# A change to a kernel

A Trainium2 kernel in raw Bass. Each change is traced through the code before it is run; then its result is given, and at the end why.

## The inputs

From the reference program:

~~~python
kernel_name = 'mk_flamingo_gated_d2_seqx_r4_555cb6'
~~~

The reference program's inputs, by name, type and shape:

~~~text
x: float32 [1, 2048, 256]
ctx_768: float32 [1, 1601, 192]
g_xattn: float32 [2]
g_ffn: float32 [2]
L0_xattn_Wq: float32 [256, 256]
L0_xattn_bq: float32 [256]
L0_xattn_Wkv: float32 [512, 192]
L0_xattn_bkv: float32 [512]
L0_xattn_Wo: float32 [256, 256]
L0_xattn_bo: float32 [256]
L0_ffn_gate_w: float32 [8, 256]
L0_ffn_shared_gate: float32 [512, 256]
L0_ffn_shared_up: float32 [512, 256]
L0_ffn_shared_down: float32 [256, 512]
L0_ffn_r_gate: float32 [8, 512, 256]
L0_ffn_r_up: float32 [8, 512, 256]
L0_ffn_r_down: float32 [8, 256, 512]
L1_xattn_Wq: float32 [256, 256]
L1_xattn_bq: float32 [256]
L1_xattn_Wk: float32 [192, 256]
L1_xattn_bk: float32 [256]
L1_xattn_Wv: float32 [192, 256]
L1_xattn_bv: float32 [256]
L1_xattn_W1: float32 [256, 512]
L1_xattn_b1: float32 [512]
L1_xattn_W2: float32 [512, 256]
L1_xattn_b2: float32 [256]
L1_ffn_Wg: float32 [256, 8]
L1_ffn_bg: float32 [8]
L1_ffn_W1: float32 [8, 256, 512]
L1_ffn_b1: float32 [8, 512]
L1_ffn_W2: float32 [8, 512, 256]
L1_ffn_b2: float32 [8, 256]
L1_ffn_gamma: float32 [256]
L1_ffn_beta: float32 [256]
~~~

## The kernel

This version passes the check below. Parts that the changes do not touch are left out, as marked.

~~~python
from contextlib import ExitStack
import concourse.bass as bass
from concourse import mybir
F32 = mybir.dt.float32
BF16 = mybir.dt.bfloat16
I32 = mybir.dt.int32
U32 = mybir.dt.uint32
ALU = mybir.AluOpType
ACT = mybir.ActivationFunctionType
AX = mybir.AxisListType
P = 128
S, D = 2048, 256
M, C = 1601, 192
H, DH = 16, 16
F, E = 512, 8
EPS = 1e-5
SCALE = 1.0 / DH ** 0.5
NT = S // P
KD = D // P
NC = -(-M // P)
MP = NC * P
CH = C // 2
QB = 512
NB = S // QB
TB = QB // P
HG = 4
NG = H // HG
KB = MP // 4
KLAST = M - 3 * KB
VW = 32
ROWS = 6 * DH
SHIFT = 3
STEPS = NG * NC * 2
# ... lines 34 to 39 left out
RUNS = [(0, 0, 0, 3), (3, 0, 1, 2), (5, 0, 2, 1)]
NL = 2 * (S // P) // 4
class Layer:
    def __init__(self, n):
# ... lines 44 to 52 stand in the diff
    ctx = ExitStack()
    with ctx:
        def sb(name, shape, dt=F32):
            return ctx.enter_context(nc.sbuf_tensor(name, shape, dt))
        layers = [Layer(0), Layer(1)]
        k_img = [nc.dram_tensor(f"k_img{l}", [3, DH, H, MP], BF16).ap() for l in range(2)]
        q_img = [nc.dram_tensor(f"q_img{l}", [3, DH, H, S], BF16).ap() for l in range(2)]
        shift_dram = [nc.dram_tensor(f"shift{l}", [SHIFT, H, S], BF16).ap() for l in range(2)]
        list_x = [nc.dram_tensor(f"list_x{l.n}", [(l.tiles + 1) * P, D], F32).ap() for l in layers]
        list_y = [nc.dram_tensor(f"list_y{l.n}", [l.tiles * P, D], F32).ap() for l in layers]
        x = sb("x", [P, NT, D])
        xn = sb("xn", [P, NT, D])
# ... lines 65 to 67 left out
        below = sb("below", [P, P])
        ones = sb("ones", [P, P])
# ... lines 70 to 73 left out
        tops = sb("tops", [1, 4])
        unsafe = sb("unsafe", [P, 1], I32)
        iota8 = sb("iota8", [P, E])
        iota_tile = sb("iota_tile", [P, 48])
        gates = sb("gates", [P, 4])
        tgate = sb("tgate", [P, 4])
# ... lines 80 to 84 left out
        w1 = sb("w1", [P, KD, 2 * D])
        b1 = sb("b1", [P, 4])
        w2 = sb("w2", [P, 4, D])
        b2 = sb("b2", [P, 2, D])
        rw = sb("rw", [P, KD, E])
        rb = sb("rb", [P, E])
        stats = sb("stats", [P, 2 * TB, 6])
        mv = sb("mv", [P, 2 * TB, 2])
        var_e = sb("var_e", [P, 2 * TB])
        var_h = sb("var_h", [P, 2 * TB])
        half_bits = sb("half_bits", [P, 2 * TB], I32)
        root_bits = sb("root_bits", [P, 2 * TB], I32)
        rstd = root_bits[:, :].bitcast(F32)
        newton = sb("newton", [P, 2 * TB])
        arena = sb("arena", [P, 28160])
        work = sb("work", [P, 5632])
        def view(region, at, shape, dt=F32):
            n = 1
            for s in shape:
                n *= s
            words = n if dt != BF16 else n // 2
            v = region[:, at:at + words]
            if dt != F32:
                v = v.bitcast(dt)
            if len(shape) == 2:
                v = v.rearrange("p (a b) -> p a b", b=shape[1])
            elif len(shape) == 3:
                v = v.rearrange("p (a b c) -> p a b c", b=shape[1], c=shape[2])
            return v, at + words
        k2, at = view(arena, 0, [H, MP], BF16)
        v_aug, at = view(arena, at, [NC, H, VW])
        q2, at = view(arena, at, [H, QB], BF16)
        probs, _ = view(arena, at, [2, HG, QB])
        xnT = [None, None]
        full = [None, None]
        for i in range(2):
            xnT[i], at = view(arena, at, [KD, QB])
            full[i], at = view(arena, at, [KD, QB])
        part = [[None] * 3, [None] * 3]
        at = 0
        for i in range(2):
            for j in range(3):
                part[i][j], at = view(work, at, [KD, QB], BF16)
        rest, at = view(work, at, [KD, QB])
        squares, at = view(work, at, [2, KD, QB], BF16)
        at = 0
        top_neg = work[:, 0:NT]
        max_full = work[0:NT, NT:NT + P]
        max_rest = work[0:NT, NT + P:NT + 2 * P]
        max_parts = [work[0:NT, NT + (4 + i) * P // 2:NT + (5 + i) * P // 2].bitcast(BF16) for i in range(SHIFT)]
        pv_sb, at = view(work, at, [QB])
        sums, at = view(work, at, [QB])
        o_norm, at = view(work, at, [2, QB])
        oT, at = view(work, at, [KD, QB])
        hidT, at = view(work, at, [4, QB])
        y_tmp, at = view(work, at, [2 * D])
        w_gate, at = view(arena, 0, [E + 1, KD, F])
        w_up, at = view(arena, at, [E + 1, KD, F])
        w_down, at = view(arena, at, [E + 1, 4, D])
        eb1, at1 = view(arena, (E + 1) * KD * F, [E, F])
        eb2, at1 = view(arena, at1, [E, D])
        got = [view(arena, H * MP // 2 + NC * H * VW + i * NT * D, [NT, D])[0] for i in range(2)]
        at = 0
# ... lines 148 to 160 left out
        at = 2 * KD * QB
# ... lines 162 to 168 left out
        rest1, _ = view(work, KD * QB, [KD, KB])
        squares1, _ = view(arena, (E + 1) * (2 * KD * F + 4 * D), [KD, KB], BF16)
        TS = 2 * NT
# ... lines 172 to 176 left out
        oh = sb("oh", [P, TS, E])
# ... lines 178 to 182 left out
        slotf = sb("slotf", [P, TS])
        slot = sb("slot", [P, TS], U32)
        tilef = sb("tilef", [P, 48])
# ... lines 186 to 188 left out
        ps = ctx.enter_context(nc.psum_tensor("ps", [P, 8, 512], F32))
        sems = {}
        def sem(name):
            if name not in sems:
                sems[name] = nc.alloc_semaphore(name)
            return sems[name]
# ... lines 195 to 198 left out
        class Chain:
            def __init__(self, eng, name):
                self.eng, self.sem, self.n = eng, sem(name), 0
            def __call__(self, ins):
                self.n += 1
                ins.then_inc(self.sem, 1)
# ... lines 205 to 241 left out
        def load_k2(eng, l, g, done):
            rows = k_img[l].rearrange("j d h s -> (j d) h s")
            for i, kj, _, n in RUNS:
                eng.dma_start(k2[i * DH:(i + n) * DH, HG * g:HG * g + HG, :],
                              rows[kj * DH:(kj + n) * DH, HG * g:HG * g + HG, :]).then_inc(done, 16)
# ... lines 247 to 272 left out
        def consts_dve():
# ... lines 274 to 277 left out
            nc.vector.memset(ones[:, :], 1.0).then_inc(s_set, 1)
# ... lines 279 to 292 left out
        def norm_rows(step, src, dst, n=TB):
# ... lines 294 to 310 left out
            for t in range(n):
                last = nc.vector.tensor_scalar(dst(t), src(t), mv[:, t, 0:1], rstd[:, t:t + 1], ALU.subtract,
                                               ALU.mult)
            return last
        def attention(L):
            l = L.n
            s_w, s_xn, s_rs, s_m1p = sem(f"attn_weights{l}"), sem(f"xn{l}"), sem(f"rest{l}"), sem(f"mid_parts{l}")
# ... lines 318 to 320 left out
            s_po = [sem(f"parts_stored{l}_{i}") for i in range(2)]
# ... lines 322 to 324 left out
            s_k2, s_q2 = [sem(f"k2_in{l}_{g}") for g in range(NG)], [sem(f"q2_in{l}_{g}") for g in range(NG)]
# ... lines 326 to 328 left out
            items += [("q", b) for b in range(NB)]
            width = lambda n: KB if items[n][0] == "k" else QB
            def load_q2(eng, at, g, done=None):
                cols = bass.ds(at, QB)
# ... lines 333 to 339 left out
            with nc.Block() as block:
                @block.sync
                def _(sp):
                    def store(n):
# ... lines 344 to 346 left out
                        store_parts(sp, (k_img if kind == "k" else q_img)[l], [part[n % 2][j][:, :, 0:w] for j in range(3)],
                                    slice(b * w, (b + 1) * w), kind == "q", s_po[n % 2])
                    if l == 0:
                        src = a["x"].rearrange("o (t p) d -> p (o t) d", p=P)
                        def load_x(b):
                            sp.dma_start(x[:, b * TB:(b + 1) * TB, :], src[:, b * TB:(b + 1) * TB, :]).then_inc(s_x[b], 16)
# ... lines 353 to 355 left out
                        for i, cols in enumerate([slice(0, 2 * KB), slice(2 * KB, M)]):
# ... lines 357 to 363 left out
                        for i, name in enumerate(["g_xattn", "g_ffn"]):
# ... lines 365 to 370 left out
                        spread_ones(sp, s_k2[0])
                    if L.mlp:
                        sp.dma_start(w1[:, :, :], a["w1"].rearrange("(k p) n -> p k n", p=P)).then_inc(s_w, 16)
                        sp.dma_start(b1[:, :], a["b1"]).then_inc(s_w, 16)
                        sp.dma_start(w2[:, :, :], a["w2"].rearrange("(k p) n -> p k n", p=P)).then_inc(s_w, 16)
                    else:
                        sp.dma_start(w2[:, 0:KD, :], a["wo"].rearrange("(k p) n -> p k n", p=P)).then_inc(s_w, 16)
# ... lines 378 to 381 left out
                    if l == 0:
                        for i in range(2):
                            sp.wait_ge(s_po[i], 96)
                        load_k2(sp, 0, 0, s_k2[0])
                        sp.wait_ge(s_sz, 32)
                    store(Q0)
                    store(Q0 + 1)
                    sp.wait_ge(s_po[0], 24 * Q0 + 48)
                    load_q2(sp, 0, 0)
                    store(Q0 + 2)
# ... lines 392 to 400 stand in the diff
                    def turned(b):
                        act.wait_ge(s_xt, b + 1)
                        nc.scalar.activation(xnT[b % 2], ps[:, 0:2, :], ACT.Copy).then_inc(s_xtc, 1)
                    def item(n):
                        kind, b = items[n]
                        w = width(n)
                        if n >= 2:
                            act.wait_ge(s_sp, n - 1)
                            act.wait_ge(s_sq, n - 1)
                            act.wait_ge(s_po[n % 2], 48 * (n // 2))
                        for k in range(KD):
                            act.wait_ge(s_pr, KD * n + k + 1)
                            src = ps[:, 4 + 2 * (n % 2) + k, 0:w]
                            if kind == "k":
                                nc.scalar.activation(full[n % 2][:, k, 0:w], src, ACT.Copy).then_inc(s_full, 1)
                                nc.scalar.activation(part[n % 2][0][:, k, 0:w], src, ACT.Copy).then_inc(s_hi, 1)
                            else:
                                nc.scalar.activation(full[n % 2][:, k, 0:w], src, ACT.Identity,
                                                     bias=bqs[:, k:k + 1], scale=SCALE).then_inc(s_full, 1)
                                nc.scalar.activation(part[n % 2][0][:, k, 0:w], src, ACT.Identity,
                                                     bias=bqs[:, k:k + 1], scale=SCALE).then_inc(s_hi, 1)
# ... lines 422 to 425 left out
                    if l == 0:
# ... lines 427 to 432 left out
                        nc.scalar.activation(bqs[:, :], bq[:, :], ACT.Copy, scale=SCALE).then_inc(s_bqs, 1)
# ... lines 434 to 438 left out
                    else:
                        act.wait_ge(s_wq[l], 48)
                        nc.scalar.activation(bqs[:, :], bq[:, :], ACT.Copy, scale=SCALE).then_inc(s_bqs, 1)
# ... lines 442 to 447 left out
                    turned(3)
                    item(Q0 + 2)
                    item(Q0 + 3)
                    if l == 0:
# ... lines 452 to 457 stand in the diff
                        if l == 0:
                            pe.wait_ge(s_xn, b // 2 + 1)
                        if b:
                            pe.wait_ge(s_xtc, b)
                        for t in range(TB):
                            for k in range(KD):
                                last = nc.tensor.transpose(ps[:, k, t * P:(t + 1) * P],
                                                           xn[:, b * TB + t, k * P:(k + 1) * P], ident[:, :])
# ... lines 466 to 528 left out
                    if l == 0:
                        pe.wait_ge(s_xtc, NB)
# ... lines 531 to 588 left out
                def _(pool):
# ... lines 590 to 592 left out
                    for n in range(len(items)):
# ... lines 594 to 596 left out
                        nc.gpsimd.tensor_tensor(squares[:, n % 2, :, 0:width(n)], full[n % 2][:, :, 0:width(n)],
                                                full[n % 2][:, :, 0:width(n)], ALU.mult).then_inc(s_sq, 1)
# ... lines 599 to 606 left out
            def keys_in(eng, groups):
                for g in groups:
                    if l == 0:
                        eng.wait_ge(s_k2[g], 48 if g else 64)
                    elif g == 0:
                        eng.wait_ge(s_kin[1], 16 * (3 * NG + 1))
            with nc.Block() as block:
# ... lines 614 to 616 left out
                def _(sp):
                    with asked(sp):
                        for i in range(2):
                            sp.wait_ge(s_po[i], 24 * Q0 + 96)
# ... lines 621 to 641 left out
                        sp.wait_ge(s_re, 16 * 4 * NG)
                @block.tensor
                def _(pe):
                    with asked(pe):
                        keys_in(pe, range(NG))
                        def head(h, first):
                            pe.wait_ge(s_hq, 48 if first else h * 48 + 48)
                            for t in range(NT):
                                bank = 4 * (t % 2)
                                if t >= 2:
                                    pe.wait_ge(s_mm, t - 1 if first else h * NT + t - 1)
# ... lines 653 to 658 left out
                            pe.wait_ge(s_mm, NT if first else h * NT + NT)
                            nc.tensor.transpose(ps[0:NT, 0, 0:P], top_neg, ident[:, :]).then_inc(s_mt, 1)
# ... lines 661 to 665 left out
                def _(dve):
                    with asked(dve):
                        def head(h, first):
                            for t in range(NT):
                                dve.wait_ge(s_ms, t + 1 if first else h * NT + t + 1)
# ... lines 671 to 673 left out
                            nc.vector.tensor_copy(max_full, ps[0:NT, 0, 0:P]).then_inc(s_mc, 1)
# ... lines 675 to 697 left out
            with nc.Block() as block:
                @block.tensor
                def _(pe):
# ... lines 701 to 717 left out
                    def weigh(b, w):
# ... lines 719 to 721 left out
                        if c == 0 and not (peeled and g < 2):
                            pe.wait_ge(s_u, b * NG + g - 1)
# ... lines 724 to 730 left out
                    def hidden(b, f, n):
                        if f == 0:
                            for i in range(2):
                                pe.wait_ge(s_oc[i], (b + 1) * 16 * HG * NG // 2)
# ... lines 735 to 739 left out
                    def output(b, pair, half, n):
                        if half == 0:
                            for i in range(2):
                                pe.wait_ge(s_oc[i], (b + 1) * 16 * HG * NG // 2)
# ... lines 744 to 775 left out
                def _(act):
                    def body(b, first):
                        for u in range(STEPS):
# ... lines 779 to 781 left out
                            if half == 0 and not (first and w < 2):
                                act.wait_ge(s_pv, b * NG * NC + w - 1)
# ... lines 784 to 786 left out
                    with act.Fori(1, NB) as b:
                        body(b, False)
                @block.vector
                def _(dve):
                    tg = tgate[:, l:l + 1]
                    def group(b, g):
                        n = b * NG + g + 1
                        dve.wait_ge(s_pv, b * NG * NC + NC * (g + 1))
# ... lines 795 to 800 left out
                        if g >= 2 or not (isinstance(b, int) and b == 0):
                            dve.wait_ge(s_oc[g % 2], (b * (NG // 2) + g // 2) * 16 * HG)
                        nc.vector.tensor_tensor(o_norm[:, g % 2, :], pv_sb, sums, ALU.mult).then_inc(s_on, 1)
                        dve.drain()
                    def tail(b, now, first_group=None):
                        group(now, NG - 1)
                        k = 0
                        if L.mlp:
                            for f in range(4):
                                dve.wait_ge(s_full7, use(b, k))
                                nc.vector.tensor_scalar(hidT[:, f, :], ps[:, 7, :], b1[:, f:f + 1], 0.0,
                                                        ALU.add, ALU.max).then_inc(s_read7, 1)
                                k += 1
                        for pair in range(2):
                            dve.wait_ge(s_full7, use(b, k))
                            nc.vector.tensor_tensor(y_tmp.rearrange("p (t d) -> p t d", d=D),
                                                    ps[:, 7, :].rearrange("p (t d) -> p t d", d=D), b2[:, :, :],
                                                    ALU.add).then_inc(s_read7, 1)
                            dve.wait_ge(s_read7, use(b, k))
                            rows = x[:, bass.ds(now * TB + 2 * pair, 2), :]
                            nc.vector.scalar_tensor_tensor(out=rows, in0=y_tmp.rearrange("p (t d) -> p t d", d=D),
                                                           scalar=tg, in1=rows, op0=ALU.mult,
                                                           op1=ALU.add).then_inc(s_xup[pair], 1)
# ... lines 824 to 829 left out
                        def tile(tensor):
                            return lambda t: (tensor[:, bass.ds(now * TB + t, 1), :]
                                              .rearrange("p a d -> p (a d)"))
                        norm_rows(step, tile(x), tile(xn)).then_inc(s_ends, 1)
                    def body(b, first):
# ... lines 835 to 838 left out
                        for g in range(1, NG - 1):
                            group(b, g)
                    body(0, True)
                    with dve.Fori(1, NB) as b:
                        body(b, False)
                    tail(NB, NB - 1)
                    dve.wait_ge(s_ends, NB)
                @block.sync
                def _(sp):
                    def gather_heads(b, g):
                        later = g == 0 and not (isinstance(b, int) and b == 0)
                        sp.wait_ge(s_on, b * NG + g + 1)
# ... lines 851 to 856 left out
                    def body(b, first):
                        if not first:
                            gather_heads(b - 1, NG - 1)
                        at = QB if first else sp.snap((b + 1) % NB * QB)
                        for g in range(NG):
                            sp.wait_ge(s_qk, b * STEPS + 2 * NC * (g + 1))
                            load_q2(sp, at, g)
                            if g < NG - 1:
                                gather_heads(b, g)
                    if l == 0:
# ... lines 867 to 874 stand in the diff
                    body(0, True)
                    with sp.Fori(1, NB) as b:
                        body(b, False)
                    gather_heads(NB - 1, NG - 1)
# ... lines 879 to 883 left out
                    for g in range(NG):
                        sp.wait_ge(s_q2[g], (NB + 1) * 16 * 4)
        def moe(L):
            l = L.n
            NTL, T = L.tiles, L.slots
# ... lines 889 to 896 stand in the diff
                    for dst, name in zip((w_gate, w_up, w_down), src):
                        w = a[name] if e == E else a[name][e]
                        eng.dma_start(dst[:, e, :, :], w.rearrange("(k p) n -> p k n", p=P)).then_inc(s_e[e], 16)
                else:
                    eng.dma_start(w_gate[:, e, :, :], a["ew1"][e].rearrange("(k p) n -> p k n", p=P)).then_inc(s_e[e], 16)
                    eng.dma_start(w_down[:, e, :, :], a["ew2"][e].rearrange("(k p) n -> p k n", p=P)).then_inc(s_e[e], 16)
# ... lines 903 to 908 stand in the diff
                                      [sem(f"k1_parts_out{l}_{i}") for i in range(2)])
            with nc.Block() as block:
                @block.sync
                def _(sp):
                    sp.dma_start(rw[:, :, :], a[f"rw{l}"].rearrange("(k p) n -> p k n", p=P)).then_inc(s_w, 16)
                    if l == 1:
                        sp.dma_start(rb[:, :], spread(a["rb1"], E)).then_inc(s_w, 16)
                        sp.dma_start(gamma[:, :], spread(a["gamma"], D)).then_inc(s_w, 16)
                        sp.dma_start(beta[:, :], spread(a["beta"], D)).then_inc(s_w, 16)
# ... lines 918 to 925 stand in the diff
                        for i in range(2):
                            sp.wait_ge(s_kd[i], 96)
                    for q in s_e:
                        sp.wait_ge(q, 16 * (3 if l == 0 else 4))
                @block.tensor
                def _(pe):
                    pe.wait_ge(s_w, 16 if l == 0 else 64)
                    def logits(b):
                        pe.wait_ge(s_xtc, b + 1)
                        for t in range(TB):
# ... lines 936 to 942 stand in the diff
                    def k_item(n):
                        for ko in range(KD):
                            if n or ko:
                                pe.wait_ge(s_kh, n * KD + ko)
                            project_k(1, ko, n, 7).then_inc(s_kp, 1)
# ... lines 948 to 950 left out
                    for b in range(NB):
                        if b >= 2:
                            pe.wait_ge(s_xtc, b - 1)
                        for t in range(TB):
                            for k in range(KD):
                                last = nc.tensor.transpose(ps[:, 2 * (b % 2) + k, t * P:(t + 1) * P],
                                                           xn[:, b * TB + t, k * P:(k + 1) * P], ident[:, :])
# ... lines 958 to 971 stand in the diff
                        k_norm(3)
                @block.scalar
# ... lines 974 to 980 stand in the diff
                            act.wait_ge(s_kp, n * KD + ko + 1)
                            if n == 1 and ko == 0:
                                act.wait_ge(s_lg, 1)
                            if n >= 2 and ko == 0:
                                act.wait_ge(s_kl, n - 1)
                                act.wait_ge(s_kd[n % 2], 48)
                            nc.scalar.activation(full1[n % 2][:, ko, :], ps[:, 7, 0:KB], ACT.Copy).then_inc(s_kf, 1)
                            if n and ko == 0:
# ... lines 989 to 1000 stand in the diff
                @block.vector
                def _(dve):
                    chain = Chain(dve, f"route_chain{l}")
                    dve.wait_ge(s_lg, 1)
                    logit_ps = ps[:, 4, 0:NT * E].rearrange("p (t e) -> p t e", e=E)
                    if l == 0:
                        chain(nc.vector.tensor_copy(lg[:, :, :], logit_ps))
                    else:
                        chain(nc.vector.tensor_tensor(lg[:, :, :], logit_ps,
                                                      rb[:, :].unsqueeze(1).broadcast_to([P, NT, E]), ALU.add))
                    for t in range(NT):
                        last = nc.vector.max(mx[:, t, :], lg[:, t, :])
                    chain(last)
                    for t in range(NT):
# ... lines 1015 to 1019 left out
                    for i in range(T):
                        last = nc.vector.tensor_scalar(oh[:, i, :], iota8[:, :], ixf[:, i % NT, i // NT:i // NT + 1],
                                                       None, ALU.is_equal)
                        if i == 0:
                            last.then_inc(s_mx, 1)
                    last.then_inc(s_oh, 1)
                    dve.wait_ge(s_ex, 1)
                    chain(nc.vector.tensor_scalar(wts[:, 1, :], wts[:, 0, :], 1.0, None, ALU.add))
                    chain(nc.vector.reciprocal(wts[:, 2, :], wts[:, 1, :]))
# ... lines 1029 to 1035 stand in the diff
                    dve.wait_ge(s_cnt, 1)
                    before = ps[:, 5, 0:T * E].rearrange("p (t e) -> p t e", e=E)
                    tots = ps[:, 6, 0:T * E].rearrange("p (t e) -> p t e", e=E)
                    chain(nc.vector.tensor_copy(tot[:, 0:T, :], tots))
                    chain(nc.vector.tensor_copy(scan[0][:, 0:T, :], tots))
                    i, step = 0, 1
                    while step < T:
                        nc.vector.tensor_copy(scan[1 - i][:, 0:step, :], scan[i][:, 0:step, :])
                        chain(nc.vector.tensor_tensor(scan[1 - i][:, step:T, :], scan[i][:, step:T, :],
                                                      scan[i][:, 0:T - step, :], ALU.add))
                        i, step = 1 - i, 2 * step
                    incl, other = scan[i], scan[1 - i]
                    chain(nc.vector.tensor_scalar(padi[:, 0, :], incl[:, T - 1, :], float(P - 1), None, ALU.add))
# ... lines 1049 to 1053 left out
                    while step < E:
                        nc.vector.tensor_copy(ends[1 - j][:, 0:step], ends[j][:, 0:step])
                        chain(nc.vector.tensor_tensor(ends[1 - j][:, step:E], ends[j][:, step:E],
                                                      ends[j][:, 0:E - step], ALU.add))
                        j, step = 1 - j, 2 * step
                    end = ends[j]
                    chain(nc.vector.tensor_tensor(padc[:, 1, :], end[:, :], padc[:, 0, :], ALU.subtract))
                    chain(nc.vector.tensor_tensor(other[:, 0:T, :], incl[:, 0:T, :], tot[:, 0:T, :], ALU.subtract))
                    chain(nc.vector.tensor_tensor(incl[:, 0:T, :], before, other[:, 0:T, :], ALU.add))
                    chain(nc.vector.tensor_tensor(other[:, 0:T, :], incl[:, 0:T, :],
# ... lines 1064 to 1080 stand in the diff
                                                    ).then_inc(s_kr, 1)
                            dve.wait_ge(s_kr, n + 1)
                            nc.vector.tensor_copy(part1[n % 2][1], rest1).then_inc(s_km, 1)
                            dve.wait_ge(s_km, n + 1)
                            nc.vector.tensor_tensor(part1[n % 2][2], rest1, part1[n % 2][1], ALU.subtract
                                                    ).then_inc(s_kl, 1)
                            dve.wait_ge(s_kl, n + 1)
                        dve.wait_ge(s_kn, 4)
                        nc.vector.tensor_reduce(norms[1][0:KC, 0:4],
                                                ps[0:KC, 3, 0:4 * 4 * H].rearrange("p (n x) -> p n x", n=4),
# ... lines 1091 to 1096 stand in the diff
                    for i in range(T):
                        nc.gpsimd.indirect_dma_start(
                            out=list_x[l], out_offset=bass.IndirectOffsetOnAxis(ap=slot[:, i:i + 1], axis=0),
                            in_=xn[:, i % NT, :], in_offset=None).then_inc(s_send, 16)
                    pool.wait_ge(s_send, 16 * T)
# ... lines 1102 to 1107 left out
            with nc.Block() as block:
                @block.sync
                def _(sp):
                    def load(i, par, first=False):
# ... lines 1112 to 1114 left out
                        sp.dma_start(rows_in[par], list_x[l][bass.ds(at, P), :]).then_inc(s_ld[par], 16)
                    def store(i, par):
                        at = i * P if isinstance(i, int) else sp.snap(i * P)
                        sp.wait_ge(s_y, i + 1)
                        sp.dma_start(list_y[l][bass.ds(at, P), :], rows_out[par]).then_inc(s_st[par], 16)
                    load(0, 0, True)
                    load(1, 1, True)
                    with sp.Fori(0, NTL // 2) as pair:
# ... lines 1123 to 1125 left out
                    store(NTL - 1, 0)
                    sp.wait_ge(s_st[0], 16 * (NTL // 2 + 1))
                    sp.wait_ge(s_st[1], 16 * (NTL // 2))
                    for i in range(2):
                        sp.wait_ge(s_ld[i], 16 * (NTL // 2 + 1))
                @block.tensor
                def _(pe):
                    def expert(i):
                        return pe.value_load(tile_e[0:1, bass.ds(i, 1)], min_val=0, max_val=L.experts - 1)
# ... lines 1135 to 1140 left out
                    def up(i, par):
                        e = expert(i)
                        pe.wait_ge(s_tc, i + 1)
                        for n, w in enumerate([w_gate, w_up] if l == 0 else [w_gate]):
# ... lines 1145 to 1155 left out
                    def down(i, par, first=False):
# ... lines 1157 to 1160 left out
                        for k in range(4):
                            last = nc.tensor.matmul(ps[:, 7, 0:D], hT[par][:, k, :],
                                                    w_down[:, bass.ds(e, 1), k, :].rearrange("p a n -> p (a n)"),
# ... lines 1164 to 1174 left out
                    with pe.Fori(1, NTL // 2) as pair:
                        step(pair * 2, 0, pair)
                        step(pair * 2 + 1, 1, pair)
                    turn_hidden(NTL - 1, 0)
                    down(NTL - 1, 0)
                @block.scalar
                def _(act):
                    def first_act(i, par):
                        if l == 0:
                            act.wait_ge(s_gu, i + 1)
                            nc.scalar.activation(act_g[par], ps[:, 2 + 2 * par, :], ACT.Silu).then_inc(s_ga, 1)
# ... lines 1186 to 1188 left out
                    def copy_hT(i, par):
                        act.wait_ge(s_ht, i + 1)
                        nc.scalar.activation(hT[par], ps[:, 6, :].rearrange("p (k n) -> p k n", n=P),
                                             ACT.Copy).then_inc(s_hc, 1)
                    first_act(0, 0)
                    with act.Fori(0, NTL // 2) as pair:
# ... lines 1195 to 1197 left out
                    copy_hT(NTL - 1, 0)
                @block.vector
                def _(dve):
# ... lines 1201 to 1204 left out
                    def hidden(i, par):
                        if l == 0:
                            dve.wait_ge(s_ga, i + 1)
                            nc.vector.tensor_tensor(hid[par], act_g[par], ps[:, 3 + 2 * par, :], ALU.mult
                                                    ).then_inc(s_h, 1)
                        else:
                            e = dve.value_load(tile_e[0:1, bass.ds(i, 1)], min_val=0, max_val=E - 1)
                            dve.wait_ge(s_gu, i + 1)
                            nc.vector.tensor_tensor(act_g[par], ps[:, 2 + 2 * par, :],
                                                    eb1[:, bass.ds(e, 1), :].rearrange("p a n -> p (a n)"), ALU.add
                                                    ).then_inc(s_first, 1)
                    def finish(i, par, half, first=False):
                        if l == 1:
                            e = dve.value_load(tile_e[0:1, bass.ds(i, 1)], min_val=0, max_val=E - 1)
# ... lines 1219 to 1223 left out
                        else:
                            nc.vector.tensor_tensor(rows_out[par], ps[:, 7, 0:D],
                                                    eb2[:, bass.ds(e, 1), :].rearrange("p a n -> p (a n)"), ALU.add
# ... lines 1227 to 1236 left out
                    with dve.Fori(1, NTL // 2 - 1) as pair:
# ... lines 1238 to 1243 left out
                    n = NTL // 2 - 1
                    hidden(2 * n + 1, 1)
                    finish(2 * n, 0, n)
                    copy_rows(2 * n + 2, 0)
                    hidden(2 * n + 2, 0)
# ... lines 1249 to 1255 stand in the diff
                @block.gpsimd
                def _(pool):
                    for t in range(NT):
                        for k in range(L.top):
                            i = k * NT + t
                            nc.gpsimd.indirect_dma_start(
                                out=got[k][:, t, :], out_offset=None, in_=list_y[l],
                                in_offset=bass.IndirectOffsetOnAxis(ap=slot[:, i:i + 1], axis=0)
                            ).then_inc(s_back[t // TB], 16)
# ... lines 1265 to 1277 left out
                    if l == 0:
                        for c in range(NC):
                            act.wait_ge(s_v, c + 1)
                            copy_v(c, c % 4).then_inc(s_va, 1)
# ... lines 1282 to 1291 stand in the diff
                    else:
                        dst = out.rearrange("o (t p) d -> p (o t) d", p=P)
                        for b in range(NB):
                            sp.wait_ge(s_xf, b + 1)
                            sp.dma_start(dst[:, b * TB:(b + 1) * TB, :], x[:, b * TB:(b + 1) * TB, :]).then_inc(s_o, 16)
                        sp.wait_ge(s_o, 16 * NB)
                @block.vector
                def _(dve):
                    tg = tgate[:, 2 + l:3 + l]
                    chain = Chain(dve, f"back_chain{l}")
                    if l == 1:
                        nc.vector.tensor_scalar(gamma[:, :], gamma[:, :], tg, None, ALU.mult)
                        chain(nc.vector.tensor_scalar(beta[:, :], beta[:, :], tg, None, ALU.mult))
                    for b in range(NB):
# ... lines 1306 to 1313 stand in the diff
                                in1=x[:, ts, :].rearrange("p t d -> p (t d)"), op0=ALU.mult, op1=ALU.add))
                            chain(norm_rows(chain, lambda t: x[:, b * TB + t, :], lambda t: xn[:, b * TB + t, :]))
                            continue
                        for t in range(b * TB, (b + 1) * TB):
                            last = nc.vector.scalar_tensor_tensor(out=xn[:, t, :], in0=got[0][:, t, :],
                                                                  scalar=wts[:, 2, t:t + 1], in1=xn[:, t, :],
                                                                  op0=ALU.mult, op1=ALU.add)
                        chain(last)
                        for t in range(b * TB, (b + 1) * TB):
                            last = nc.vector.scalar_tensor_tensor(out=got[0][:, t, :], in0=got[1][:, t, :],
                                                                  scalar=wts[:, 1, t:t + 1], in1=xn[:, t, :],
                                                                  op0=ALU.mult, op1=ALU.add)
                        chain(last)
                        chain(norm_rows(chain, lambda t: got[0][:, b * TB + t, :], lambda t: got[0][:, b * TB + t, :]))
                        gb = gamma[:, :].unsqueeze(1).broadcast_to([P, TB, D])
                        bb = beta[:, :].unsqueeze(1).broadcast_to([P, TB, D])
                        chain(nc.vector.tensor_tensor(got[0][:, ts, :], got[0][:, ts, :], gb, ALU.mult))
                        chain(nc.vector.tensor_tensor(x[:, ts, :], x[:, ts, :], bb, ALU.add))
                        nc.vector.tensor_tensor(x[:, ts, :], x[:, ts, :], got[0][:, ts, :], ALU.add).then_inc(s_xf, 1)
# ... lines 1333 to 1340 left out
        for L in layers:
            attention(L)
# ... lines 1343 to 1346 left out
            moe(L)
# ... lines 1348 to 1351 left out
def layout(inputs, np):
# ... lines 1353 to 1357 left out
    col = lambda b: flat(b.reshape(-1, P).T)
    turn = lambda w: flat(np.swapaxes(w.reshape(w.shape[:-1] + (H, DH)), -1, -2)).reshape(w.shape)
    return {
# ... lines 1361 to 1370 left out
        "wv1": t["L1_xattn_Wv"], "bv1": t["L1_xattn_bv"], "w1": t["L1_xattn_W1"], "b1": col(t["L1_xattn_b1"]),
        "w2": t["L1_xattn_W2"], "bo1": t["L1_xattn_b2"],
# ... lines 1373 to 1375 left out
def kernel(**inputs):
# ... lines 1377 to 1383 left out
    out = nc.dram_tensor("out_x", (1, S, D), F32, kind="ExternalOutput").ap()
# ... lines 1385 to 1387 left out
~~~

## The check

Each version is built for the chip and then run in the instruction-level simulator with its race detector on. The run must end, and the outputs must be finite and agree with the reference within bounds. A version can fail by a data race, a semaphore race, a deadlock, NaN or inf, wrong values, a read of memory that it has not written, or a refusal by the build. The simulator fills memory that was never written with NaN and refuses most reads of bytes that still belong to an earlier tile. The race detector takes semaphore waits and drains, with what follows from them, as order. Queue order serves between TensorE's matmuls and transposes, except in the row-tile case below; on another engine it does not order a compute instruction's write after an earlier compute instruction's read, whatever the distance. It also counts as data races, when nothing orders them, two engines on one PSUM bank and 32-partition quadrant, reads included; two matmuls from different row tiles of one tiling mode into one bank and quadrant; and two Pool instructions in which different Q7 cores both read or both write the same 16 partitions, the cores being counted from each operand's start partition. A wait on an engine's compute instruction covers its earlier compute instructions. Most reads of SBUF or PSUM bytes last written under another tensor's name are refused, padding included.

## Change 1, to the kernel above

~~~diff
--- before.py
+++ after.py
@@ -44,9 +44,8 @@
         self.n = n
         self.mlp = n == 1
         self.top = n + 1
-        self.shared = NT if n == 0 else 0
         self.slots = self.top * NT
-        self.tiles = self.shared + self.slots + E - 1
+        self.tiles = self.slots + E - 1
         self.tiles += 1 - self.tiles % 2
         self.experts = E + (n == 0)
 def build(nc, a, out, stage=99):
@@ -392,9 +391,6 @@
                     store(Q0 + 3)
                     for g in range(1, NG):
                         load_q2(sp, 0, g)
-                    if l == 0:
-                        for g in range(1, NG):
-                            load_k2(sp, 0, g, s_k2[g])
                     sp.wait_ge(s_w, 16 * (5 if L.mlp else 3))
                 @block.scalar
                 def _(act):
@@ -452,6 +448,10 @@
                         values(range(7, NC))
                         act.wait_ge(s_gate, 32)
                         nc.scalar.activation(tgate[:, :], gates[:, :], ACT.Tanh)
+                        for i in range(2):
+                            act.wait_ge(s_po[i], 96)
+                        for g in range(1, NG):
+                            load_k2(act, 0, g, s_k2[g])
                 @block.tensor
                 def _(pe):
                     def transpose_block(b):
@@ -867,8 +867,8 @@
                         load_wk(sp, 1)
                         load_wv(sp, 1)
                         load_wq(sp, 1)
-                    n = L.tiles + 1 - L.shared
-                    sp.dma_start(list_x[l].rearrange("(t p) d -> p t d", p=P)[:, L.shared:, :],
+                    n = L.tiles + 1
+                    sp.dma_start(list_x[l].rearrange("(t p) d -> p t d", p=P),
                                  zero[:, :].unsqueeze(1).broadcast_to([P, n, D])).then_inc(s_fill, 16)
                     for i in range(2):
                         sp.wait_ge(s_po[i], 24 * Q0 + 96)
@@ -889,8 +889,8 @@
             s_w, s_e = sem(f"router_in{l}"), [sem(f"expert_in{l}_{e}") for e in range(L.experts)]
             s_xn, s_xt, s_xtc = sem(f"moe_xn{l}"), sem(f"moe_xT{l}"), sem(f"moe_xTc{l}")
             s_lg, s_oh, s_cnt, s_slot = sem(f"logits{l}"), sem(f"onehot{l}"), sem(f"counts{l}"), sem(f"slots{l}")
-            s_mx, s_ex, s_send, s_sh, s_xs = (sem(f"tops{l}"), sem(f"top_exp{l}"), sem(f"rows_sent{l}"),
-                                              sem(f"shared_sent{l}"), sem(f"rows_scaled{l}"))
+            s_mx, s_ex, s_send, s_xs = (sem(f"tops{l}"), sem(f"top_exp{l}"), sem(f"rows_sent{l}"),
+                                        sem(f"rows_scaled{l}"))
             def load_expert(eng, e):
                 if l == 0:
                     src = (("sg", "su", "sd") if e == E else ("rg", "ru", "rd"))
@@ -903,6 +903,14 @@
                     eng.dma_start(eb1[:, e, :], spread(a["eb1"][e], F)).then_inc(s_e[e], 16)
                     eng.dma_start(eb2[:, e, :], spread(a["eb2"][e], D)).then_inc(s_e[e], 16)
             rxT = [view(work, i * KD * QB, [KD, QB])[0] for i in range(2)]
+            rxT += [w1[:, :, :], w2[:, :, :].rearrange("p a b -> p (a b)").rearrange("p (k q) -> p k q", q=QB)]
+            at = 2 * KD * QB
+            sh_hT, at = view(work, at, [4, QB])
+            sh_act, at = view(work, at, [2, QB])
+            sh_y, at = view(work, at, [2, D])
+            s_sg, s_sa, s_hm, s_sd, s_sy, s_sx = (sem(f"shared_up{l}"), sem(f"shared_act{l}"), sem(f"shared_hidden{l}"),
+                                                  sem(f"shared_down{l}"), sem(f"shared_out{l}"), sem(f"shared_added{l}"))
+            GP = 2
             s_kp, s_kf, s_kh, s_ks, s_kn = (sem(f"k1_projected{l}"), sem(f"k1_full{l}"), sem(f"k1_high{l}"),
                                             sem(f"k1_squared{l}"), sem(f"k1_summed{l}"))
             s_kr, s_km, s_kl, s_kd = (sem(f"k1_rest{l}"), sem(f"k1_mid{l}"), sem(f"k1_low{l}"),
@@ -918,8 +926,6 @@
                     for e in ([E] if l == 0 else []) + list(range(E)):
                         load_expert(sp, e)
                     if l == 0:
-                        sp.dma_start(list_x[0][0:S, :].rearrange("(t p) d -> p t d", p=P), xn[:, :, :]
-                                     ).then_inc(s_sh, 16)
                         for n in range(4):
                             sp.wait_ge(s_kl, n + 1)
                             store_parts(sp, k_img[1], part1[n % 2], slice(n * KB, (n + 1) * KB), False, s_kd[n % 2])
@@ -936,7 +942,7 @@
                             n = b * TB + t
                             for k in range(KD):
                                 last = nc.tensor.matmul(ps[:, 4, n * E:(n + 1) * E],
-                                                        rxT[b % 2][:, k, t * P:(t + 1) * P], rw[:, k, :],
+                                                        rxT[b][:, k, t * P:(t + 1) * P], rw[:, k, :],
                                                         start=(k == 0), stop=(k == KD - 1), skip_group_check=True)
                         if b == NB - 1:
                             last.then_inc(s_lg, 1)
@@ -958,14 +964,46 @@
                         last.then_inc(s_xt, 1)
                         if b:
                             logits(b - 1)
+                    def counts():
+                        pe.wait_ge(s_oh, 1)
+                        nc.tensor.matmul(ps[:, 5, 0:T * E], below[:, :], oh[:, 0:T, :], start=True, stop=True)
+                        nc.tensor.matmul(ps[:, 6, 0:T * E], ones[:, :], oh[:, 0:T, :], start=True, stop=True
+                                         ).then_inc(s_cnt, 1)
+                    def shared_up(b, f):
+                        n = 4 * b + f
+                        if n >= 2:
+                            pe.wait_ge(s_hm, n - 1)
+                        for i, w in enumerate([w_gate, w_up]):
+                            for k in range(KD):
+                                last = nc.tensor.matmul(ps[:, 2 * (n % 2) + i, :], w[:, E, k, f * P:(f + 1) * P],
+                                                        rxT[b][:, k, :], start=(k == 0), stop=(k == KD - 1))
+                        last.then_inc(s_sg, 1)
+                    def shared_down(b):
+                        for t in range(TB):
+                            n = TB * b + t
+                            if t == 0:
+                                pe.wait_ge(s_hm, 4 * b + 4)
+                            if n >= 2:
+                                pe.wait_ge(s_sy, n - 1)
+                            for f in range(4):
+                                last = nc.tensor.matmul(ps[:, (7, 4)[n % 2], 0:D], sh_hT[:, f, t * P:(t + 1) * P],
+                                                        w_down[:, E, f, :], start=(f == 0), stop=(f == 3))
+                            last.then_inc(s_sd, 1)
                     logits(NB - 1)
                     if l == 0:
+                        pe.wait_ge(s_e[E], 48)
+                        shared_up(0, 0)
+                        shared_up(0, 1)
+                    counts()
+                    if l == 0:
+                        for b in range(NB):
+                            for f in range(2 if b == 0 else 1, 4):
+                                shared_up(b, f)
+                            if b + 1 < NB:
+                                shared_up(b + 1, 0)
+                            shared_down(b)
+                        pe.wait_ge(s_sy, NT)
                         k_item(0)
-                    pe.wait_ge(s_oh, 1)
-                    nc.tensor.matmul(ps[:, 5, 0:T * E], below[:, :], oh[:, 0:T, :], start=True, stop=True)
-                    nc.tensor.matmul(ps[:, 6, 0:T * E], ones[:, :], oh[:, 0:T, :], start=True, stop=True
-                                     ).then_inc(s_cnt, 1)
-                    if l == 0:
                         for n in range(1, 4):
                             k_norm(n - 1)
                             k_item(n)
@@ -974,7 +1012,7 @@
                 def _(act):
                     for b in range(NB):
                         act.wait_ge(s_xt, b + 1)
-                        nc.scalar.activation(rxT[b % 2], ps[:, 2 * (b % 2):2 * (b % 2) + 2, :],
+                        nc.scalar.activation(rxT[b], ps[:, 2 * (b % 2):2 * (b % 2) + 2, :],
                                              ACT.Copy).then_inc(s_xtc, 1)
                     def k_item(n):
                         for ko in range(KD):
@@ -989,12 +1027,37 @@
                                 act.wait_ge(s_kn, n)
                             nc.scalar.activation(squares1[:, ko, :], ps[:, 7, 0:KB], ACT.Square).then_inc(s_ks, 1)
                             nc.scalar.activation(part1[n % 2][0][:, ko, :], ps[:, 7, 0:KB], ACT.Copy).then_inc(s_kh, 1)
-                    if l == 0:
-                        k_item(0)
+                    def shared_act(b, f):
+                        n = 4 * b + f
+                        act.wait_ge(s_sg, n + 1)
+                        if n >= 2:
+                            act.wait_ge(s_hm, n - 1)
+                        ins = nc.scalar.activation(sh_act[:, n % 2, :], ps[:, 2 * (n % 2), :], ACT.Silu)
+                        if b >= GP:
+                            ins.then_inc(s_sa, 1)
+                            return
+                        if b:
+                            act.wait_ge(s_sd, TB * b)
+                        nc.scalar.activation(sh_hT[:, f, :], ps[:, 2 * (n % 2) + 1, :], ACT.Copy).then_inc(s_sa, 1)
+                    def shared_out(b):
+                        for t in range(TB):
+                            n = TB * b + t
+                            act.wait_ge(s_sd, n + 1)
+                            if n >= 2:
+                                act.wait_ge(s_sx, n - 1)
+                            nc.scalar.activation(sh_y[:, n % 2, :], ps[:, (7, 4)[n % 2], 0:D], ACT.Identity,
+                                                 scale=tgate[:, 2:3]).then_inc(s_sy, 1)
                     act.wait_ge(s_mx, 1)
                     if l == 0:
                         nc.scalar.activation(wts[:, 0, :], mx[:, :, 0], ACT.Exp, scale=-1.0).then_inc(s_ex, 1)
-                        for n in range(1, 4):
+                        for b in range(NB):
+                            for f in range(1 if b else 0, 4):
+                                shared_act(b, f)
+                            if b < GP:
+                                shared_out(b)
+                            if b + 1 < NB:
+                                shared_act(b + 1, 0)
+                        for n in range(4):
                             k_item(n)
                     else:
                         nc.scalar.activation(wts[:, 0, :], wts[:, 2, :], ACT.Exp).then_inc(s_ex, 1)
@@ -1029,7 +1092,6 @@
                     if l == 1:
                         chain(nc.vector.tensor_tensor(wts[:, 1, :], wts[:, 0, :], wts[:, 2, :], ALU.mult))
                     else:
-                        dve.wait_ge(s_sh, 16)
                         for t in range(NT):
                             last = nc.vector.tensor_scalar(xn[:, t, :], xn[:, t, :], wts[:, 2, t:t + 1], None, ALU.mult)
                         last.then_inc(s_xs, 1)
@@ -1064,17 +1126,30 @@
                                                   padc[:, 1, :].unsqueeze(1).broadcast_to([P, T, E]), ALU.add))
                     chain(nc.vector.tensor_tensor(incl[:, 0:T, :], other[:, 0:T, :], oh[:, 0:T, :], ALU.mult))
                     chain(nc.vector.tensor_reduce(slotf[:, 0:T], incl[:, 0:T, :], AX.X, ALU.add))
-                    nc.vector.tensor_scalar(slot[:, 0:T], slotf[:, 0:T], float(L.shared * P), None, ALU.add
-                                            ).then_inc(s_slot, 1)
-                    routed = NTL - L.shared
-                    chain(nc.vector.memset(tilef[:, :], float(E)))
-                    tv = tilef[:, L.shared:NTL]
-                    chain(nc.vector.memset(tv, 0.0))
+                    nc.vector.tensor_copy(slot[:, 0:T], slotf[:, 0:T]).then_inc(s_slot, 1)
+                    chain(nc.vector.memset(tilef[:, :], 0.0))
+                    tv = tilef[:, 0:NTL]
                     for e in range(E - 1):
-                        chain(nc.vector.scalar_tensor_tensor(out=tv, in0=iota_tile[:, 0:routed], scalar=end[:, e:e + 1],
+                        chain(nc.vector.scalar_tensor_tensor(out=tv, in0=iota_tile[:, 0:NTL], scalar=end[:, e:e + 1],
                                                              in1=tv, op0=ALU.is_ge, op1=ALU.add))
                     chain(nc.vector.tensor_copy(tile_e[:, :], tilef[:, :]))
-                    if l == 0:
+                    def shared_hidden(b, f):
+                        n = 4 * b + f
+                        dve.wait_ge(s_sa, n + 1)
+                        if f == 0:
+                            dve.wait_ge(s_sd, TB * b)
+                        nc.vector.tensor_tensor(sh_hT[:, f, :], sh_act[:, n % 2, :], ps[:, 2 * (n % 2) + 1, :], ALU.mult
+                                                ).then_inc(s_hm, 1)
+                    if l == 0:
+                        for b in range(GP, NB):
+                            for f in range(4):
+                                shared_hidden(b, f)
+                            for t in range(TB):
+                                n = TB * b + t
+                                dve.wait_ge(s_sd, n + 1)
+                                nc.vector.scalar_tensor_tensor(out=x[:, n, :], in0=ps[:, (7, 4)[n % 2], 0:D],
+                                                               scalar=tgate[:, 2:3], in1=x[:, n, :], op0=ALU.mult,
+                                                               op1=ALU.add).then_inc(s_sy, 1)
                         for n in range(4):
                             dve.wait_ge(s_kh, KD * (n + 1))
                             nc.vector.tensor_tensor(rest1, full1[n % 2], part1[n % 2][0], ALU.subtract
@@ -1091,6 +1166,18 @@
                                                 AX.X, ALU.max)
                 @block.gpsimd
                 def _(pool):
+                    if l == 0:
+                        for b in range(GP):
+                            for f in range(4):
+                                n = 4 * b + f
+                                pool.wait_ge(s_sa, n + 1)
+                                nc.gpsimd.tensor_tensor(sh_hT[:, f, :], sh_hT[:, f, :], sh_act[:, n % 2, :], ALU.mult
+                                                        ).then_inc(s_hm, 1)
+                            for t in range(TB):
+                                n = TB * b + t
+                                pool.wait_ge(s_sy, n + 1)
+                                nc.gpsimd.tensor_tensor(x[:, n, :], x[:, n, :], sh_y[:, n % 2, :], ALU.add
+                                                        ).then_inc(s_sx, 1)
                     pool.wait_ge(s_slot, 1)
                     if l == 0:
                         pool.wait_ge(s_xs, 1)
@@ -1249,7 +1336,6 @@
                     finish(2 * n + 1, 1, n)
                     finish(2 * n + 2, 0, n + 1)
             s_back = [sem(f"rows_back{l}_{t}") for t in range(4)]
-            s_ysh = [sem(f"shared_back{l}_{b}") for b in range(NB)]
             s_o, s_xf = sem(f"out{l}"), sem(f"x_final{l}")
             s_v, s_va = sem(f"next_v_projected{l}"), sem(f"next_v_copied{l}")
             with nc.Block() as block:
@@ -1282,10 +1368,6 @@
                 @block.sync
                 def _(sp):
                     if l == 0:
-                        for b in range(NB):
-                            sp.dma_start(got[1][:, b * TB:(b + 1) * TB, :],
-                                         list_y[0][b * QB:(b + 1) * QB, :].rearrange("(t p) d -> p t d", p=P)
-                                         ).then_inc(s_ysh[b], 16)
                         spread_ones(sp, s_kin[1], 2)
                         for g in range(NG):
                             load_k2(sp, 1, g, s_kin[1])
@@ -1306,8 +1388,6 @@
                         ts = slice(b * TB, (b + 1) * TB)
                         dve.wait_ge(s_back[b], 16 * TB * L.top)
                         if l == 0:
-                            dve.wait_ge(s_ysh[b], 16)
-                            chain(nc.vector.tensor_tensor(got[0][:, ts, :], got[0][:, ts, :], got[1][:, ts, :], ALU.add))
                             chain(nc.vector.scalar_tensor_tensor(
                                 out=x[:, ts, :].rearrange("p t d -> p (t d)"),
                                 in0=got[0][:, ts, :].rearrange("p t d -> p (t d)"), scalar=tg,
~~~

### Trace

1. Hunks in order.
 - Layer: `shared` goes; `tiles` = 16+7 = 23 for l=0 and 32+7 = 39 for l=1.
 - Attention block 1: `load_k2` for g=1..3 moves from sync to ACT, behind `s_po[i] >= 96`.
 - Zero fill of `list_x` now covers all `L.tiles + 1` tiles.
 - moe names: `s_sh` is dropped. `rxT` gains views of `w1` and `w2`. `sh_hT`, `sh_act` and `sh_y` are placed in `work`. Semaphores `s_sg, s_sa, s_hm, s_sd, s_sy, s_sx` are new, and GP=2.
 - Sync: the shared-row DMA and its `s_sh` go.
 - PE: `logits` uses `rxT[b]`. `counts`, `shared_up` (banks 0-3) and `shared_down` (banks 7/4) are added, and `k_item(0)` moves behind `s_sy >= NT`.
 - ACT: `shared_act` and `shared_out` are added; `k_item(0)` moves after them.
 - DVE: the `s_sh` wait goes; slot and tile tables are simplified; shared work for b=2,3 is added.
 - Pool: shared work for b=0,1 is added ahead of the scatter.
 - Final block: the `s_ysh` loads, waits and add go.

2. Moved `load_k2`. Can `s_po >= 96` be met by query stores while key stores are unfinished? Items 0 and 2 give 2·48 = 96 on `s_po[0]`. ACT's `item(4)` already waited 48·(4//2) = 96 before it produced item 4, and item 5 does the same for `s_po[1]`. All key parts have therefore landed. `keys_in` still waits 48 for each moved group, and three RUNS give 48.

3. Tile tables. Routed slots start at 0 and `tile_e` counts `end` over `iota_tile[:, 0:NTL]`, with 39 ≤ 48. The fill writes all 24 or 40 tiles, so unused rows stay zero. NTL is odd in both layers, as the trailing `store(NTL - 1, 0)` needs. `tensor_copy` from F32 to U32 gives the same integers as adding 0.

4. `rxT[2]` and `rxT[3]`. `w1` is [P,2,512] and `w2` is [P,4,256], viewed as 2×512, so the shapes fit. In moe(0) `w2` held `wo`, whose users sit in an earlier Block, and attention(1) reloads both. In moe(1) attention(1) is finished with them. Each buffer is written once per layer under its own name.

5. Space in `work`: `sh_hT` is 2048..4095, `sh_act` 4096..5119, `sh_y[0]` 5120..5375 and `sh_y[1]` 5376..5631. The end is 5632, exactly the tensor's size.

6. PSUM at the start. `shared_up(0,0)` writes banks 0 and 1. `logits(3)` waited `s_xtc >= 4`, so ACT has read the transposes. `shared_down` n=1 writes bank 4, which DVE read as logits. `counts()` waited `s_oh >= 1`, which follows that read.

7. PSUM reuse. `shared_up` n waits `s_hm >= n-1`, the product of tile n-2, which follows ACT's Silu and the Copy or DVE read. For n=2 the value is 1 and for n=15 it is 14. `shared_down` n waits `s_sy >= n-1`, the evacuation of n-2 from the same bank. `k_item(0)` writes bank 7 after `s_sy >= 16`. `k_norm` uses bank 3 later, after `s_hm` 16.

8. Two engines increment `s_hm`. Could DVE's ninth arrive among Pool's eight? DVE's `shared_hidden(2,0)` waits `s_sd >= 8`. PE reaches `s_sd` 8 only past `s_hm >= 8`, so all eight Pool increments come first.

9. Two engines also increment `s_sy`. PE n=8 waits only 7, so ACT's n=7 looks exposed. DVE's first increment follows `s_sa >= 12`, though, and ACT issues `shared_act(2,0)` after `shared_out(1)`. A wait on the later ACT instruction covers the n=7 evacuation.

10. `sh_hT` rewrites. ACT for b=1 waits `s_sd >= 4`. DVE for b=2 waits 8 and for b=3 waits 12. `sh_act[n%2]` is rewritten after `s_hm >= n-1`. Pool's operands are SBUF only, and its in-place multiply keeps each core on its own partitions.

11. Deadlock. PE does ups 0 and 1, then `counts`, without waiting on Pool. ACT needs `s_mx`, which DVE gives before `s_ex`. Pool b=0,1 needs only ACT. DVE joins at b=2 after its routing chain, whose needs (`s_ex`, `s_cnt`) are met. For b=2, `up(2,2)` waits `s_hm >= 9` from DVE, which needs `s_sa` 9 and `s_sd` 8, both already issued upstream. No cycle appears.

12. Values. `x += tgate[2]·shared`, then later `x += tg·routed` with the same gate column `2 + l`. `rxT` holds the unscaled rows, as the old shared DMA sent. DVE's scaling of `xn` loses the `s_sh` wait, but the transposes that read `xn` precede `s_lg`.

13. Pool's last reads of `sh_y`. Pool at n=6 reads `sh_y[0]` and at n=7 reads `sh_y[1]`, raising `s_sx` to 7 and 8. The only waiter is ACT's `act.wait_ge(s_sx, n - 1)`, whose largest value, at n=7, is 6. That covers Pool's n=0..5 only. For b≥2 DVE evacuates directly and never touches `s_sx`. PE's `pe.wait_ge(s_sy, NT)` proves that ACT wrote `sh_y`, not that Pool read it. Pool then scatters, and the printed scatter wait on `s_send` is its own. Pool's n=6 and n=7 adds are therefore unordered with anything in ACT's `k_item` loop.

14. Does `k_item` write those bytes? `full1` and `part1` have their placement in omitted lines after `at = 2 * KD * QB`, so this is inferred. With KB = 416, `full1` needs 2·832 words and `part1` 6·416 = 2496. The arena holds experts up to 27648 and `squares1` up to 28064, so only 96 words remain there. `rest1` takes 1024..1855. The line `if n == 1 and ko == 0: act.wait_ge(s_lg, 1)` points to item 1 reusing old `rxT` space, which fits one `full1` at 0..831. What remains from 2048 is 2496+832 = 3328 words, ending at 5376. That covers all of `sh_y[0]`. Putting `part1` pieces below 2048 instead leaves the same 3328.

15. The collision. `k_item(0)` on ACT waits only `s_kp`, hence PE, hence `s_sy` 16. Its writes, or those of item 1, reach 5120..5375 while Pool's n=6 read has no edge to them. Pool would normally finish long before, but the detector takes semaphores and drains as order, not elapsed time. The other shared buffers are covered: `sh_act` and `sh_hT` by `s_hm` and `s_sd`.

16. Weighing. Semaphore mixing, banks, values and progress all close. The open edge is `sh_y[0]`, read by Pool at n=6 with `s_sx` waited only to 6, against the next layer's key buffers in the same `work` words. The doubt is the unprinted placement, though the space sum leaves little room elsewhere. The forecast is a data race.

Verdict before the run: it fails with a data race (chance of passing: 30 in 100).

### Result

The version failed with a data race.

~~~text
RaceCondition: Single-core race (core 0)
WRITE(work) without proper synchronization with prior op READ(work) which is Pool instruction #39, but this WRITE is only synchronized with Pool instructions through #38.
Prior Instruction I-4732 :  PL TensorTensor wait:S[shared_out0]>=7 out=[dt.float32@x_set+1536:[[4096, 128], [1, 256]]] in=[dt.float32@x_set+1536:[[4096, 128], [1, 256]], dt.float32@work_set+5120:[[5632, 128], [1, 256]]] op=AluOpType.add  update:S[shared_added0]++1
Current Instruction I-4459 : ACT Activation wait:S[k1_projected0]>=2 out=[dt.float32@work_set+4960:[[5632, 128], [1, 416]]] in=[dt.float32@ps_set+3584:[[4096, 128], [1, 416]], 0, 1, 0] func=ActivationFunctionType.Copy  update:S[k1_full0]++1
~~~

## Trying a fix

Steps 13 to 15 found it: Pool instruction #39 is the n=6 add reading `sh_y[0]` at 5120, and ACT waits `s_sx` only to 6. The write at 4960 is `full1[0]`, ko=1, rather than `part1`. ACT must wait for Pool's final adds before its first key write.

~~~diff
--- before.py
+++ after.py
@@ -1058,4 +1058,5 @@
                             if b + 1 < NB:
                                 shared_act(b + 1, 0)
+                        act.wait_ge(s_sx, TB * GP)
                         for n in range(4):
                             k_item(n)
~~~

Pool raises `s_sx` once for each of TB * GP = 8 tiles, so the wait covers both buffers of `sh_y`. DVE writes key parts only after `s_kh` from ACT and inherits this order. Pool reaches 8 from ACT results issued earlier, before its scatter waits, so no cycle arises. The remaining risk is a hidden fault in left-out placements or later blocks; the printed counts favour a pass. Chance of passing: 86 in 100.

The patched version passed the check.

The pass confirms that the wait for 8 closes the race in the simulator; the patched version was not run on a chip. It cures the fault and keeps the change. It gives up any overlap of Pool's last two adds with ACT's `k_item(0)`. The cause's "before its first key write" is too strict: the write for `ko` = 0 takes words 4544..4959 and misses `sh_y`. Its "final adds" also asks for one add more than the reported write needs: that write ends at 5375 and `sh_y[1]` starts at 5376, so for it a count of 7 would do. No other printed place needs the same mend.

## Why change 1 failed

The deciding rule is the check's: waits and drains give order, and a wait proves only what it counted and what is ordered before that. PE's wait on `s_sy` counts writes of `sh_y` and evacuations, not Pool's reads. Before the change `k_item` met no `sh_y` there. The Trainium skill's architecture overview calls unsynchronised access by independent engines a real hazard, so the order is missing on a chip too. Whether Pool would be late enough was not run.

The trace in hindsight. The forecast was right, by the real cause. Step 13 decided it, and steps 14 and 15 rested on an unprinted placement. The message settles that: the write at 4960 is the second half of `full1[0]`, which therefore spans 4544..5375 and ends where the space sum did. Step 4 is false in "Each buffer is written once per layer": in layer 0 `w2` takes `wo` and then the `rxT[3]` copy, and in layer 1 `w1` and `w2` each take a load and a copy. Those are two writes, in separate Blocks and harmless. The pass of the patched version bears out steps 8, 9 and 11 for the simulator.

To carry over. When scratch in a reused region is handed from one engine to another through a two-slot ring, check that the region's next writer is ordered, by its own wait or through another engine's, after the consumer's last read of the bytes that it overwrites. The ring's own waits stop two short, and a wait on the producer's semaphore does not by itself cover the consumer's last two reads.
